# A change to a kernel

A Trainium2 kernel in raw Bass. Each change is traced through the code before it is run; then its result is given, and at the end why.

## The inputs

From the reference program:

~~~python
kernel_name = 'mk_decoder_postln_d1_seqx_r8_24f122'
~~~

The reference program's inputs, by name, type and shape:

~~~text
x: float32 [16, 128, 256]
ctx_512: float32 [16, 128, 64]
L0_attn_Wqkv_w: float32 [288, 256]
L0_attn_Wqkv_b: float32 [288]
L0_attn_out_w: float32 [256, 256]
L0_attn_out_b: float32 [256]
L0_ffn_gate_w: float32 [256, 8]
L0_ffn_base_gate_up: float32 [256, 1024]
L0_ffn_base_down: float32 [512, 256]
L0_ffn_expert_gate_up: float32 [8, 256, 1024]
L0_ffn_expert_down: float32 [8, 512, 256]
~~~

## The kernel

This version passes the check below. Parts that the changes do not touch are left out, as marked.

~~~python
from contextlib import ExitStack
import numpy as np
import concourse.bass as bass
from concourse import mybir
F32 = mybir.dt.float32
F32R = mybir.dt.float32r
BF16 = mybir.dt.bfloat16
ALU = mybir.AluOpType
ACT = mybir.ActivationFunctionType
AX = mybir.AxisListType
# ... lines 11 to 16 stand in the diff
EPS = 1e-5
# ... lines 18 to 24 stand in the diff
SLOTS = SORTED + SORTED % 2
NO_ROW = 8191
TO_128 = 1.5 * 2.0 ** 30
GROUP = 512
TILES = GROUP // P
GROUPS_FIRST = 2
RING = 3
# ... lines 32 to 35 left out
PIECES = HALF // PIECE
ROUTE_COLS = 2 * P + SLOTS + EXPERTS * EXPERTS + PICKS + 1 + EXPERTS
PE_ORDER = [
    ("s_proj", 0, 1), ("c_max", 2, 0), ("s_main", 0, 2), ("s_turn", 0, 3), ("c_max", 3, 0), ("s_res", 0, 1), ("s_main", 1, 2),
    ("c_shift", 0, 0), ("s_max", 0, 3), ("c_sum", 1, -1), ("c_main", 0, 0), ("c_out", 0, -1), ("c_main", 1, 0), ("s_sum", 0, 2),
    ("s_max", 1, 3), ("c_turn", 0, 1), ("c_main", 2, 0), ("s_qkv", 0, 4), ("s_shift", 0, 3), ("c_max", 0, 1), ("x2_logit", 0, -3),
# ... lines 42 to 65 stand in the diff
FIRST_STEP, LAST_STEP = -max(DELTAS), B - 1 - min(DELTAS)
UNROLL = 4
LOOP_FROM = 2 - min(DELTAS)
LOOP_STEPS = (B - max(DELTAS) - LOOP_FROM) // UNROLL * UNROLL
SCORE_USE = {"s_max": ("s_max_read", 2), "s_main": ("s_exp", 2), "c_max": ("c_max_read", 4), "c_main": ("c_exp", 4)}
PROB_USE = {"s_exp": ("s_summed", 1), "c_exp": ("c_summed", 2)}
SUM_USE = {"s_sum": ("s_sum_read", 1), "c_sum": ("c_sum_read", 1)}
MISC_USE = {
    "s_qkv": [("s_qkv_read", 1, 1)],
    "s_turn": [("s_q_read", 2, 1), ("s_q_read", 2, 2), ("s_k_read", 1, 1)],
# ... lines 76 to 82 stand in the diff
    "x2_turn": [("x2_read", 1, 1)],
    "x2_logit": [("x2_logit_read", 1, 1)],
}
class Seq:
    def __init__(self, off, i=None, stride=2):
        self.off, self.i, self.stride = off, i, stride
    def at(self, per, plus=0):
        v = per * self.off + plus
        return v if self.i is None else self.i * (self.stride * per) + v
    def back(self, n):
        return Seq(self.off - n, self.i, self.stride)
    @property
    def odd(self):
        return self.off % 2
    @property
    def exists(self):
        return 0 <= self.off < B if self.i is None else self.off >= 0
def wait(eng, sem, seq, per=1, upto=None):
    assert seq.i is None or seq.exists
    if seq.exists:
        eng.wait_ge(sem, seq.at(per, per if upto is None else upto))
# ... lines 104 to 110 stand in the diff
        n = self._at(stage, unit, part)
        return ((seq.off - self.uses[n][3]) * len(self.uses) + n) % self.slots
    def wait_free(self, eng, sems, stage, unit, seq, part=0):
        n = self._at(stage, unit, part)
        at = (seq.off - self.uses[n][3]) * len(self.uses) + n
        while True:
            at -= self.slots
            step, m = divmod(at, len(self.uses))
            _, _, _, delta, name, per, upto = self.uses[m]
            if step + delta < -2 * len(self.uses):
                return
            before = Seq(step + delta, seq.i, seq.stride)
            assert seq.i is None or before.exists
            if before.exists:
                eng.wait_ge(sems[name], before.at(per, upto))
                return
def rings():
    score, prob, summed, misc = [], [], [], []
    for stage, unit, delta in ACT_ORDER:
# ... lines 130 to 132 left out
    for stage, unit, delta in PE_ORDER:
        if stage in SCORE_USE:
            name, per = SCORE_USE[stage]
            score.append((stage, unit, 0, delta, name, per, unit + 1))
        if stage in SUM_USE and unit == 0:
            name, per = SUM_USE[stage]
# ... lines 139 to 145 stand in the diff
    split = nc.dram_tensor("split_w", (EXPERTS, 4 * PIECES, P, PIECE), F32, kind="Internal").ap()
    with ExitStack() as both:
        def sb(name, shape, dt=F32, scope=both):
            return scope.enter_context(nc.sbuf_tensor(name, shape, dt))
        stream = sb("stream", [P, B, D])
# ... lines 151 to 157 left out
        base_loaded = both.enter_context(nc.semaphore("base_loaded"))
        base_split = both.enter_context(nc.semaphore("base_split"))
        x2_stored = both.enter_context(nc.semaphore("x2_stored"))
        split_stored = [both.enter_context(nc.semaphore(f"split_stored{p}")) for p in range(2)]
# ... lines 162 to 166 left out
def attention(nc, x, xT, ctx, ctxT, wqkvT, bqkv, woT, bo, consts, stream, ident, eps, base_gu, base_down,
              gate_w, gate, base_hi, base_lo, base_dn, base_loaded, base_split, expert_w, split, split_stored, xT2, x2, x2_stored,
              logits):
    score_ring, prob_ring, sum_ring, misc_ring = rings()
    with ExitStack() as scope:
        def sb(name, shape, dt=F32):
            return scope.enter_context(nc.sbuf_tensor(name, shape, dt))
# ... lines 174 to 180 stand in the diff
        mask_qk, mask_kq = sb("mask_qk", [P, 4, P], BF16), sb("mask_kq", [P, 4, P], BF16)
        blk_s, blk_c = cst[:, 3 * P:3 * P + 2], cst[:, 3 * P + 2:3 * P + 6]
        neg_s, neg_c = cst[0:32, 3 * P + 6:3 * P + 14], cst[0:32, 3 * P + 14:3 * P + 22]
        raw_wqkv, raw_wo = sb("raw_wqkv", [P, 2, QKV]), sb("raw_wo", [P, 2, D])
# ... lines 185 to 194 stand in the diff
        k_s = two("k_s", [P, 2, S], F32R)
        v_s = two("v_s", [P, 32])
        max_s = sb("max_s", [P, 32])
        sumT_s = sb("sumT_s", [P, 512])
# ... lines 199 to 205 stand in the diff
        k_c = two("k_c", [P, 2, 4, S], F32R)
        v_c = two("v_c", [P, 2 * 144])
        max_c = sb("max_c", [P, 32])
        sumT_c = sb("sumT_c", [P, 512])
        rden_c = sb("rden_c", [P, 32])
        ctx_c = sb("ctx_c", [P, D])
# ... lines 212 to 231 stand in the diff
        def f32(ap):
            return ap.bitcast(F32)
        def value_places(v):
            return v[:].rearrange("p (a c) -> p a c", a=2)[:, :, 0:128].rearrange("p a (j s) -> p a j s", j=4)
        def run(eng, order, stages):
            def step(s, i=None):
                for stage, unit, delta in order:
                    seq = Seq(s + delta, i, UNROLL)
                    if seq.exists:
                        stages[stage](seq, unit)
            for s in range(FIRST_STEP, LAST_STEP + 1):
                step(s)
        def wait_loaded(eng, sems, seq, loads=1):
            v = 16 * loads * (seq.off // 2 + 1)
            eng.wait_ge(sems[seq.odd], v if seq.i is None else seq.i * (8 * loads * seq.stride) + v)
        block = scope.enter_context(nc.Block())
        @block.sync
        def _(sp):
            sp.dma_start(raw_wqkv[:], wqkvT.rearrange("(k p) n -> p k n", p=P)).then_inc(sem["weights_loaded"], 16)
            sp.dma_start(cst[:], consts[:, 0:CONST_COLS]).then_inc(sem["consts_loaded"], 16)
            sp.dma_start(b_qkv[:], bqkv.partition_broadcast(P)).then_inc(sem["weights_loaded"], 16)
            def load_wo():
                sp.dma_start(raw_wo[:], woT.rearrange("(k p) n -> p k n", p=P)).then_inc(wo_loaded, 16)
                sp.dma_start(b_o[:], bo.partition_broadcast(P)).then_inc(wo_loaded, 16)
            def load_xT(seq, unit):
                tokens = bass.ds(seq.at(S), S)
                wait(sp, sem["xT_split"], seq.back(2))
                sp.dma_start(xT_in[seq.odd][:], xT.rearrange("(k p) t -> p k t", p=P)[:, :, tokens])\
# ... lines 260 to 269 stand in the diff
                wait(sp, sem["ctx_v_set"], seq.back(2))
                sp.dma_start(ctxT_in[seq.odd][:], ctxT[:, :, tokens]).then_inc(ctx_loaded[seq.odd], 16)
                sp.dma_start(ctx_in[seq.odd][:], ctx[tokens, :]).then_inc(ctx_loaded[seq.odd], 16)
            def load_base(seq, unit):
                if seq.off == 0:
                    sp.dma_start(raw_base[:], base_gu.rearrange("(k p) n -> p k n", p=P)).then_inc(base_loaded, 16)
                    sp.dma_start(base_dn[:], base_down.rearrange("(k p) n -> p k n", p=P)).then_inc(base_loaded, 16)
                    sp.dma_start(gate[:], gate_w.rearrange("(k p) n -> p k n", p=P)).then_inc(base_loaded, 16)
            def load_w(seq, unit):
                wait(sp, sem["w_low"], seq.back(2), 3)
                sp.dma_start(raw_w[seq.odd][:], expert_w[seq.off]).then_inc(w_loaded[seq.odd], 16)
            def store_w(seq, unit):
                wait(sp, sem["w_low"], seq, 3)
                for part in range(2):
                    at = PIECES * (2 * part + seq.odd)
                    sp.dma_start(split[seq.off // 2, at:at + PIECES].rearrange("c p n -> p c n"),
                                 f32(halves[seq.odd][:, part, :]).rearrange("p (c n) -> p c n", n=PIECE)).then_inc(split_stored[seq.odd], 16)
# ... lines 287 to 293 stand in the diff
        @block.gpsimd
        def _(pool):
            for p in range(2):
                pool.memset(v_s[p][:], 0.0)
                zero = pool.memset(v_c[p][:], 0.0)
            zero.then_inc(sem["values_set"], 1)
            pool.wait_ge(sem["values_set"], 1)
            for p in range(2):
                pool.memset(v_s[p][:, HD:HD + 1], 1.0)
# ... lines 303 to 314 stand in the diff
                    pool.wait_ge(base_loaded, 48)
                if k in (0, 1):
# ... lines 317 to 329 stand in the diff
                wait(pool, sem["c_main_full"], seq.back(2), 4)
                for a in range(2):
                    ins = pool.tensor_tensor(
# ... lines 333 to 339 stand in the diff
                p = seq.odd
                wait_loaded(act, ctx_loaded, seq, 2)
                wait(act, sem["ctx_k_set"], seq.back(1))
                act.copy(k_split[:], ctxT_in[p][:]).then_inc(sem["ctx_k_hi"], 1)
            def c_values(seq, unit):
                p = seq.odd
                wait_loaded(act, ctx_loaded, seq, 2)
                wait(act, sem["c_summed"], seq.back(2), 2)
# ... lines 348 to 359 stand in the diff
                wait(act, sem["s_qkv_read"], seq)
                wait(act, sem["s_k_full"], seq.back(1))
                wait(act, sem["s_summed"], seq.back(2))
                q = qkv[:, 0:D].rearrange("p (n c) -> p n c", c=32)
                act.copy(rows_s[:, 0:8, 0:32], q)
                act.copy(rows_s[:, 0:8, 64:96], q)
                act.copy(rows_s[:, 8, 0:64].rearrange("p (r d) -> p r d", d=HD), qkv[:, D:D + HD].unsqueeze(1).broadcast_to([P, 4, HD]))
                act.copy(v_s[p][:, 0:HD], qkv[:, D + HD:QKV]).then_inc(sem["s_rows_hi"], 1)
            def s_turn(seq, unit):
                wait(act, sem["s_main_full"], seq.back(2), 2)
                for u in range(2):
                    n = misc_ring.slot("s_turn", 0, seq, u)
# ... lines 372 to 377 stand in the diff
                prob_ring.wait_free(act, sem, stage, unit, seq)
                act.activation(prob[:, m, :], scores[:, n, :], ACT.Exp, scale=scale).then_inc(sem[exped], 1)
            def s_exp(seq, unit):
                exp_unit("s_exp", "s_main", unit, seq, 2, SCALE_S, "s_main_full", "s_exp")
            def c_exp(seq, unit):
                exp_unit("c_exp", "c_main", unit, seq, 4, SCALE_X, "c_main_full", "c_exp")
            def s_read(seq, unit):
                n = sum_ring.slot("s_sum", 0, seq)
                wait(act, sem["s_summed"], seq)
                wait(act, sem["s_out_full"], seq.back(1))
                act.copy(sumT_s[:], sums[:, n, :]).then_inc(sem["s_sum_read"], 1)
            def c_read(seq, a):
                n = sum_ring.slot("c_sum", 0, seq)
                wait(act, sem["c_summed"], seq, 2)
                wait(act, sem["c_out_full"], seq.back(1))
                act.copy(sumT_c[:], sums[:, n, :]).then_inc(sem["c_sum_read"], 1)
            def s_proj(seq, unit):
                n = misc_ring.slot("s_proj", 0, seq)
                wait(act, sem["s_ctx_full"], seq)
                wait(act, sem["s_res_full"], seq.back(1))
                act.copy(ctxT_hi[:], misc[:, n, 0:2 * S].rearrange("p (k t) -> p k t", k=2)).then_inc(sem["s_ctx_hi"], 1)
# ... lines 399 to 410 left out
            def c_log(seq, unit):
# ... lines 412 to 414 left out
            def c_rows(seq, unit):
                wait(act, sem["x1_set"], seq)
                wait(act, sem["c_q_full"], seq.back(1), 2)
                for part in (0, 2):
                    for a in range(2):
                        ins = act.copy(
# ... lines 421 to 423 left out
            def c_turn(seq, unit):
# ... lines 425 to 430 left out
            def w_high(seq, unit):
                p, n = seq.odd, HALF // 2
                wait_loaded(act, w_loaded, seq)
                if unit == 0 and seq.off >= 2:
                    wait_loaded(act, split_stored, seq.back(2), 2)
                act.copy(halves[p][:, 0, n * unit:n * unit + n], raw_w[p][:, n * unit:n * unit + n]).then_inc(sem["w_high"], 1)
            def x2_logit(seq, unit):
                n = misc_ring.slot("x2_logit", 0, seq)
                wait(act, sem["x2_logit"], seq)
                act.copy(logits[:, seq.off, :], misc[:, n, 0:EXPERTS]).then_inc(sem["x2_logit_read"], 1)
            def x2_read(seq, unit):
                n = misc_ring.slot("x2_turn", 0, seq)
                wait(act, sem["x2_turned"], seq)
                act.copy(xT2[:, :, S * seq.off:S * seq.off + S], misc[:, n, 0:2 * S].rearrange("p (k t) -> p k t", k=2))\
                    .then_inc(sem["x2_read"], 1)
            act.preload_act_table_set("natural_log_exp_and_others")
            act.wait_ge(sem["weights_loaded"], 32)
# ... lines 448 to 454 stand in the diff
        def _(dve):
            dve.memset(max_s[:], 0.0)
            dve.memset(eps[:], EPS).then_inc(sem["tables"], 1)
            dve.wait_ge(sem["consts_loaded"], 16)
            dve.tensor_copy(ident_r[:], cst[:, 0:P]).then_inc(sem["tables"], 1)
            dve.wait_ge(sem["w_hi"], 1)
            dve.tensor_tensor(wqkv_lo[:], raw_wqkv[:], f32(wqkv_hi[:]), ALU.subtract).then_inc(sem["w_split"], 1)
# ... lines 462 to 465 left out
            for p in range(2):
                dve.tensor_copy(k_s[p][96:128], blk_s[96:128].unsqueeze(2).broadcast_to([32, 2, S]))
                for a in range(2):
                    ins = dve.tensor_copy(k_c[p][96:128, a], blk_c[96:128].unsqueeze(2).broadcast_to([32, 4, S]))
            ins.then_inc(sem["tables"], 1)
            def s_bias(seq, unit):
                n = misc_ring.slot("s_qkv", 0, seq)
                wait(dve, sem["s_qkv_full"], seq)
                wait(dve, sem["s_rows_lo"], seq.back(1))
                dve.tensor_tensor(qkv[:], misc[:, n, 0:QKV], b_qkv[:], ALU.add).then_inc(sem["s_qkv_read"], 1)
            def s_rows(seq, unit):
                wait(dve, sem["s_rows_hi"], seq)
                dve.tensor_tensor(rows_s[:, 0:8, 32:64], qkv[:, 0:D].rearrange("p (n c) -> p n c", c=32),
                                  f32(rows_s[:, 0:8, 0:32]), ALU.subtract)
                dve.tensor_tensor(rows_s[:, 8, 64:96].rearrange("p (r d) -> p r d", d=HD),
# ... lines 481 to 492 stand in the diff
                if unit == 0:
                    wait(dve, sem[shifted], seq.back(1))
                dve.tensor_reduce(out_[:, 8 * unit:8 * unit + 8], scores[:, n, :].rearrange("p (h k) -> p h k", k=S),
                                  AX.X, ALU.max).then_inc(sem[read], 1)
            def s_max(seq, unit):
                row_max("s_max", unit, seq, 2, "s_max_full", "s_max_read", max_s, "s_shift_full")
            def c_max(seq, unit):
                row_max("c_max", unit, seq, 4, "c_max_full", "c_max_read", max_c, "c_shift_full")
            def shift_rows(stage, seq, q, neg, full, read):
                n = misc_ring.slot(stage, 0, seq)
                wait(dve, sem[full], seq)
                dve.tensor_tensor(q[seq.odd][96:128], misc[0:32, n, 0:S].unsqueeze(1).broadcast_to([32, 8, S]),
                                  neg.unsqueeze(2).broadcast_to([32, 8, S]), ALU.mult).then_inc(sem[read], 1)
            def s_shift(seq, unit):
                shift_rows("s_shift", seq, q_s, neg_s, "s_shift_full", "s_shift_read")
            def c_shift(seq, unit):
                shift_rows("c_shift", seq, q_c, neg_c, "c_shift_full", "c_shift_read")
            def s_den(seq, unit):
                n = misc_ring.slot("s_out", 0, seq)
                wait(dve, sem["s_out_full"], seq)
                wait(dve, sem["s_ctx"], seq.back(1))
                dve.reciprocal(rden_s[:], misc[:, n, :].rearrange("p (m s) -> p m s", s=32)[:, :, HD:HD + 1].squeeze(2))\
                    .then_inc(sem["s_den_set"], 1)
            def s_out(seq, unit):
                n = misc_ring.slot("s_out", 0, seq)
                part = misc[:, n, :].rearrange("p (i h b s) -> p i h b s", i=4, h=2, b=2)
                wait(dve, sem["s_den_set"], seq)
                wait(dve, sem["s_ctx_full"], seq.back(2))
                for g in range(2):
                    ins = dve.tensor_tensor(ctx_s[seq.odd][:, P * g:P * g + P].rearrange("p (i b d) -> p i b d", i=4, b=2),
                                            part[:, :, g, :, 0:HD],
                                            rden_s[:].rearrange("p (i h b) -> p i h b", i=4, h=2)[:, :, g, :].unsqueeze(3)
                                            .broadcast_to([P, 4, 2, HD]), ALU.mult)
                ins.then_inc(sem["s_ctx"], 1)
            def s_proj(seq, unit):
                n = misc_ring.slot("s_proj", 0, seq)
# ... lines 529 to 555 stand in the diff
                dve.memset(norm[k]["t"][:, 0:1], 0.0)
                dve.bn_aggr(norm[k]["mv"][:], norm[k]["stats"][:]).then_inc(sem[f"{k}_mv"], 1)
            def newton(k, seq, unit):
                r, t, mv, done = norm[k]["r"], norm[k]["t"], norm[k]["mv"], sem[f"{k}_newton"]
                if unit == 0:
                    wait(dve, sem[f"{k}_rsqrt0"], seq)
# ... lines 562 to 582 stand in the diff
                dve.tensor_tensor(k_split[64:96], ctxT_in[p][64:96], f32(k_split[64:96]), ALU.subtract).then_inc(sem["ctx_k_lo"], 1)
            def c_rows(seq, unit):
                wait(dve, sem["c_rows_hi"], seq)
                for a in range(2):
                    ins = dve.tensor_tensor(
# ... lines 588 to 590 left out
                ins.then_inc(sem["c_rows_lo"], 1)
            def w_low(seq, third):
                p, n = seq.odd, HALF // 3
                if third == 0:
                    wait(dve, sem["w_high"], seq, 2)
                dve.tensor_tensor(halves[p][:, 1, n * third:n * third + n], raw_w[p][:, n * third:n * third + n],
                                  f32(halves[p][:, 0, n * third:n * third + n]), ALU.subtract).then_inc(sem["w_low"], 1)
            def c_den(seq, unit):
# ... lines 599 to 603 left out
            def c_out(seq, unit):
                n = misc_ring.slot("c_out", 0, seq)
                part = misc[:, n, :].rearrange("p (g j a s) -> p g j a s", g=4, j=4, a=2)
                wait(dve, sem["c_den_set"], seq)
                wait(dve, sem["c_res"], seq.back(1))
                for a in range(2):
                    ins = dve.tensor_tensor(
                        ctx_c[:, P * a:P * a + P].rearrange("p (j g d) -> p g j d", j=4, g=4), part[:, :, :, a, 0:XD],
                        rden_c[:].rearrange("p (g j a) -> p g j a", g=4, j=4)[:, :, :, a].unsqueeze(3).broadcast_to([P, 4, 4, XD]),
                        ALU.mult)
                ins.then_inc(sem["c_ctx"], 1)
            def c_res(seq, unit):
                wait(dve, sem["c_ctx"], seq)
# ... lines 617 to 631 stand in the diff
            def three(out_, a_hi, a_lo, w_hi, w_lo, first, last):
                pe.matmul(out_, a_hi, w_hi, start=first, stop=False)
# ... lines 634 to 640 stand in the diff
                    mm = three(misc[:, n, 0:QKV], xT_hi[p][:, k, :], xT_lo[p][:, k, :], wqkv_hi[:, k, :], wqkv_lo[:, k, :],
                               k == 0, k == 1)
                mm.then_inc(sem["s_qkv_full"], 1)
            def s_turn(seq, unit):
                wait(pe, sem["s_rows_lo"], seq)
                if seq.i is None and seq.off == 0:
                    pe.wait_ge(sem["tables"], 3)
                for u in range(2):
                    n = misc_ring.slot("s_turn", 0, seq, u)
                    misc_ring.wait_free(pe, sem, "s_turn", 0, seq, u)
                    for j in range(4):
                        mm = pe.transpose(misc[0:96, n, S * j:S * j + S].bitcast(F32R), rows_s[:, 4 * u + j, :], ident_r[:])
                    mm.then_inc(sem["s_q_full"], 1)
                n = misc_ring.slot("s_turn", 0, seq, 2)
                misc_ring.wait_free(pe, sem, "s_turn", 0, seq, 2)
                pe.transpose(misc[0:96, n, 0:S].bitcast(F32R), rows_s[:, 8, :], ident_r[:]).then_inc(sem["s_k_full"], 1)
            def s_max(seq, unit):
                p, n = seq.odd, score_ring.slot("s_max", unit, seq)
                wait(pe, sem["s_q_read"], seq, 2, unit + 1)
                wait(pe, sem["s_k_read"], seq)
                score_ring.wait_free(pe, sem, "s_max", unit, seq)
                for bank in range(2):
                    at = 512 * bank
# ... lines 664 to 673 left out
            def s_shift(seq, unit):
                shift("s_shift", seq, max_s, "s_max_read", 2, "s_shift_full")
            def c_shift(seq, unit):
                shift("c_shift", seq, max_c, "c_max_read", 4, "c_shift_full")
            def s_main(seq, b):
# ... lines 679 to 681 left out
                for bank in range(2):
                    at = 512 * bank
# ... lines 684 to 686 left out
                mm.then_inc(sem["s_main_full"], 1)
            def s_sum(seq, unit):
                p, n = seq.odd, sum_ring.slot("s_sum", 0, seq)
                wait(pe, sem["s_exp"], seq, 2)
                wait(pe, sem["s_rows_hi"], seq)
                sum_ring.wait_free(pe, sem, "s_sum", 0, seq)
                for h in range(2):
                    for b in range(2):
                        at = 64 * h + 32 * b
# ... lines 696 to 698 left out
            def turn_sums(stage, seq, unit, source, read, full):
                n = misc_ring.slot(stage, unit, seq)
                wait(pe, sem[read], seq)
                misc_ring.wait_free(pe, sem, stage, unit, seq)
# ... lines 703 to 705 left out
            def s_out(seq, b):
                turn_sums("s_out", seq, b, sumT_s, "s_sum_read", "s_out_full")
            def c_out(seq, a):
                turn_sums("c_out", seq, a, sumT_c, "c_sum_read", "c_out_full")
            def s_proj(seq, unit):
                n = misc_ring.slot("s_proj", 0, seq)
                wait(pe, sem["s_ctx"], seq)
                misc_ring.wait_free(pe, sem, "s_proj", 0, seq)
                for k in range(2):
# ... lines 715 to 729 stand in the diff
                    n = misc_ring.slot("c_turn", 0, seq, u)
                    misc_ring.wait_free(pe, sem, "c_turn", 0, seq, u)
                    for j in range(4):
                        mm = pe.transpose(misc[0:96, n, S * j:S * j + S].bitcast(F32R), rows_c[:, 4 * u + j, :], ident_r[:])
                    mm.then_inc(sem["c_q_full"], 1)
            def c_max(seq, unit):
# ... lines 736 to 738 left out
                score_ring.wait_free(pe, sem, "c_max", unit, seq)
# ... lines 740 to 753 left out
                wait(pe, sem["c_exp"], seq, 4, 2 * a + 2)
# ... lines 755 to 764 left out
                wait(pe, sem["x2_set"], seq)
# ... lines 766 to 771 left out
                wait(pe, sem["x2_read"], seq)
# ... lines 773 to 779 left out
            run(pe, PE_ORDER, dict(s_qkv=s_qkv, s_turn=s_turn, s_max=s_max, s_shift=s_shift, s_main=s_main, s_sum=s_sum, s_out=s_out,
                         s_proj=s_proj, s_res=s_res, c_turn=c_turn, c_max=c_max, c_shift=c_shift, c_main=c_main,
                         c_sum=c_sum, c_out=c_out, x2_turn=x2_turn, x2_logit=x2_logit))
def experts(nc, split, split_stored, routing, x2, x2_stored, shared, stream, xT2, eps, ident, logits, base_hi, base_lo, base_dn,
            base_loaded, base_split, out):
    with ExitStack() as scope:
        def sb(name, shape, dt=F32):
            return scope.enter_context(nc.sbuf_tensor(name, shape, dt))
        def two(name, shape, dt=F32):
            return [sb(f"{name}{p}", shape, dt) for p in range(2)]
        def three(name, shape, dt=F32):
            return [sb(f"{name}{p}", shape, dt) for p in range(3)]
# ... lines 792 to 800 left out
        cst = sb("route_cst", [P, ROUTE_COLS])
        earlier = cst[:, 0:P]
        lanes = cst[:, P:2 * P]
        starts = cst[:, 2 * P:2 * P + SLOTS]
        at = 2 * P + SLOTS
        before = cst[:, at:at + EXPERTS * EXPERTS].rearrange("p (n m) -> p n m", m=EXPERTS)
# ... lines 807 to 832 left out
        slot = {n: sb(f"found_{n}", [P, SLOTS]) for n in "lane id none".split()}
# ... lines 834 to 838 left out
        stats, mv = sb("stats", [P, B, 6]), sb("mv", [P, B, 2])
# ... lines 840 to 843 left out
        sem = {n: scope.enter_context(nc.semaphore("b_" + n)) for n in names}
# ... lines 845 to 851 left out
        uses = sum(base_uses[:GROUPS_FIRST], []) + [("sorted", j, 0) for j in range(SORTED)] + sum(base_uses[GROUPS_FIRST:], [])
        outs = [("base", t) for t in range(TILES * GROUPS_FIRST)] + [("sorted", j) for j in range(SORTED)] +\
            [("base", t) for t in range(TILES * GROUPS_FIRST, B)]
        FIRST_OUTS = TILES * GROUPS_FIRST
# ... lines 856 to 869 left out
        def f32(ap):
            return ap.bitcast(F32)
# ... lines 872 to 876 left out
        def _(sp):
# ... lines 878 to 888 left out
            for e in range(RING, EXPERTS):
                done = sp.value_load(free_after[0:1, e - RING:e - RING + 1], min_val=FIRST_OUTS, max_val=FIRST_OUTS + SORTED)
# ... lines 891 to 938 left out
        def _(act):
# ... lines 940 to 982 left out
            for n, (a, b) in enumerate(NORM_PARTS):
# ... lines 984 to 988 left out
                for t in range(a, HALVES[n]):
                    ins = act.activation(stream[:, t, :], stream[:, t, :], ACT.Identity, bias=shift[:, t:t + 1], scale=rstd[:, t:t + 1])
# ... lines 991 to 993 left out
        def _(dve):
# ... lines 995 to 1107 left out
                        .then_inc(sem["summed"], 1)
                    dve.wait_ge(sem["summed"], CHOICES * t + c + 1)
# ... lines 1110 to 1115 left out
            def variance(n):
                a, b = NORM_PARTS[n]
                dve.wait_ge(sem["aggr"], b)
                for t in range(a, b):
                    ins = dve.bn_aggr(mv[:, t, :], stats[:, t, :])
# ... lines 1121 to 1130 left out
            def scale(n, a, b):
                for t in range(a, b):
                    ins = dve.tensor_scalar(stream[:, t, :], stream[:, t, :], mv[:, t, 0:1], rstd[:, t:t + 1], ALU.subtract, ALU.mult)
# ... lines 1134 to 1205 left out
        def _(pe):
# ... lines 1207 to 1232 left out
            def base_half(g, c, h):
                u, at = use_of("base", g, c), INNER * h + P * c
# ... lines 1235 to 1296 left out
            def outer(j):
                o = outs.index(("sorted", j))
                into = y_bank(o)
                def w(part, c):
                    at = 2 * INNER + D * (c % 2)
# ... lines 1302 to 1345 left out
def constants():
# ... lines 1347 to 1351 left out
    at = 3 * P
    for b in range(2):
        c[:, at + b] = np.where(r < 96, r % 32 // HD == b, (r < 96 + HEADS) & (r % 2 == b))
    for j in range(4):
        c[:, at + 2 + j] = np.where(r < 96, r % 32 // XD == j, r % 4 == j)
# ... lines 1357 to 1362 stand in the diff
    parts = [
        (p[:, None] < p[None, :]),
        np.tile(p, (P, 1)),
        np.tile(P * np.arange(SLOTS), (P, 1)),
# ... lines 1367 to 1395 left out
~~~

## The check

Each version is built for the chip and then run in the instruction-level simulator with its race detector on. The run must end, and the outputs must be finite and agree with the reference within bounds. A version can fail by a data race, a semaphore race, a deadlock, NaN or inf, wrong values, a read of memory that it has not written, or a refusal by the build. The simulator fills memory that was never written with NaN and refuses most reads of bytes that still belong to an earlier tile. The race detector takes semaphore waits and drains, with what follows from them, as order. Queue order serves between TensorE's matmuls and transposes, except in the row-tile case below; on another engine it does not order a compute instruction's write after an earlier compute instruction's read, whatever the distance. It also counts as data races, when nothing orders them, two engines on one PSUM bank and 32-partition quadrant, reads included; two matmuls from different row tiles of one tiling mode into one bank and quadrant; and two Pool instructions in which different Q7 cores both read or both write the same 16 partitions, the cores being counted from each operand's start partition. A wait on an engine's compute instruction covers its earlier compute instructions. Most reads of SBUF or PSUM bytes last written under another tensor's name are refused, padding included.

## Change 1, to the kernel above

~~~diff
--- before.py
+++ after.py
@@ -11,6 +11,7 @@
 B, S, D = 16, 128, 256
 HEADS, HD = 16, 16
 XKV, XG, XD = 8, 4, 8
+XT_BUFS = 4
 INNER, EXPERTS = 512, 8
 P = 128
 QKV = D + 2 * HD
@@ -18,7 +19,7 @@
 MASKED = -1e30
 SCALE_S = float(HD) ** -0.5
 SCALE_X = float(XD) ** -0.5
-CONST_COLS = 3 * P + 22
+CONST_COLS = 4 * P + 22
 CHOICES = 2
 PICKS = CHOICES * B
 SORTED = (CHOICES * B * S + EXPERTS * (P - 1)) // P
@@ -42,24 +43,23 @@
     ("c_sum", 0, 0), ("c_main", 3, 0), ("s_out", 0, 2), ("x2_turn", 0, -2), ("c_max", 1, 1),
 ]
 ACT_ORDER = [
-    ("s_proj", 0, 1), ("x2_read", 0, -3), ("c_values", 0, 0), ("s_turn", 0, 3), ("s_exp", 0, 2), ("c_log", 0, -2),
+    ("s_proj", 0, 1), ("x2_read", 0, -3), ("c_values", 0, 0), ("s_turn", 0, 3), ("s_keys", 0, 3), ("s_exp", 0, 2), ("c_log", 0, -2),
     ("c_rsqrt", 0, -2), ("s_split", 0, 4), ("s_exp", 1, 2), ("s_log", 0, 1), ("s_rsqrt", 0, 1), ("c_keys", 0, 2),
-    ("c_read", 0, -1), ("c_exp", 0, 0), ("c_rows", 0, 1), ("c_exp", 1, 0), ("c_turn", 0, 1), ("c_exp", 2, 0), ("w_high", 0, 2),
+    ("c_read", 0, -1), ("c_exp", 0, 0), ("s_ln", 0, 1), ("c_rows", 0, 1), ("c_exp", 1, 0), ("c_turn", 0, 1), ("c_exp", 2, 0), ("c_ln", 0, -2), ("w_high", 0, 2),
     ("s_read", 0, 2), ("x2_logit", 0, -3), ("w_high", 1, 2), ("s_rows", 0, 4), ("c_exp", 3, 0),
 ]
 DVE_ORDER = [
     ("w_low", 2, 0), ("s_den", 0, 1), ("s_out", 0, 1), ("c_max", 1, 0), ("s_rows", 0, 3), ("s_proj", 0, 1), ("c_max", 2, 0),
-    ("c_stats", 0, -2), ("c_keys", 0, 1), ("s_turn", 0, 3), ("c_aggr", 0, -2), ("c_max", 3, 0), ("s_res", 0, 1),
-    ("c_newton", 0, -2), ("s_stats", 0, 1), ("c_newton", 1, -2), ("s_aggr", 0, 1), ("c_shift", 0, 0), ("s_newton", 0, 1),
-    ("s_max", 0, 3), ("s_newton", 1, 1), ("c_newton", 2, -2), ("s_newton", 2, 1), ("s_ln", 0, 1), ("w_low", 0, 1),
-    ("c_den", 0, -1), ("c_ln", 0, -2), ("c_rows", 0, 1), ("c_out", 0, -1), ("s_max", 1, 3), ("c_res", 0, -1), ("w_low", 1, 1),
+    ("c_stats", 0, -2), ("c_keys", 0, 1), ("c_aggr", 0, -2), ("c_max", 3, 0),     ("c_newton", 0, -2), ("s_stats", 0, 1), ("c_newton", 1, -2), ("s_aggr", 0, 1), ("c_shift", 0, 0), ("s_newton", 0, 1),
+    ("s_max", 0, 3), ("s_newton", 1, 1), ("c_newton", 2, -2), ("s_newton", 2, 1), ("s_newton", 3, 1), ("w_low", 0, 1),
+    ("c_den", 0, -1), ("c_newton", 3, -2), ("c_rows", 0, 1), ("c_out", 0, -1), ("s_max", 1, 3), ("c_res", 0, -1), ("w_low", 1, 1),
     ("s_bias", 0, 4), ("s_shift", 0, 3), ("c_max", 0, 1),
 ]
 POOL_ORDER = [
-    ("base_split", 0, -3), ("c_keys", 0, -2), ("x_bias", 0, -1), ("s_split", 0, 1),
+    ("base_split", 0, -3), ("c_keys", 0, -2), ("s_split", 0, 1),
 ]
 SP_ORDER = [
-    ("load_xT", 0, 4), ("load_ctx", 0, 2), ("load_base", 0, 2), ("load_x", 0, 2), ("store_w", 0, 0), ("load_w", 0, 3),
+    ("load_xT", 0, 4), ("load_ctx", 0, 2), ("load_base", 0, 2), ("store_w", 0, 0), ("load_w", 0, 3),
     ("store_x2", 0, -2),
 ]
 DELTAS = [d for order in (PE_ORDER, ACT_ORDER, DVE_ORDER, POOL_ORDER, SP_ORDER) for _, _, d in order]
@@ -76,7 +76,6 @@
     "s_shift": [("s_shift_read", 1, 1)],
     "s_out": [("s_ctx", 1, 1)],
     "s_proj": [("s_ctx_read", 1, 1)],
-    "s_res": [("s_res_read", 1, 1)],
     "c_turn": [("c_q_read", 2, 1), ("c_q_read", 2, 2)],
     "c_shift": [("c_shift_read", 1, 1)],
     "c_out": [("c_ctx", 1, 1)],
@@ -104,7 +103,7 @@
 class Ring:
     def __init__(self, slots, uses):
         self.slots, self.uses = slots, uses
-        assert 2 * len(uses) % slots == 0
+        assert slots > 0
     def _at(self, stage, unit, part):
         return next(n for n, u in enumerate(self.uses) if u[:3] == (stage, unit, part))
     def slot(self, stage, unit, seq, part=0):
@@ -139,7 +138,7 @@
             summed.append((stage, unit, 0, delta, name, per, 1))
         for part, (name, per, upto) in enumerate(MISC_USE.get(stage, [])):
             misc.append((stage, unit, part, delta, name, per, unit + 1 if upto is None else upto))
-    return Ring(2, score), Ring(4, prob), Ring(2, summed), Ring(2, misc)
+    return Ring(2, score), Ring(4, prob), Ring(1, summed), Ring(2, misc)
 def decoder_layer(nc, x, xT, ctx, ctxT, wqkvT, bqkv, woT, bo, gate_w, base_gu, base_down, expert_w, consts, routing, out):
     x2 = nc.dram_tensor("x2", (B * S, D), F32, kind="Internal").ap()
     shared = nc.dram_tensor("chosen_y", (CHOICES * B * S, D), F32, kind="Internal").ap()
@@ -174,7 +173,8 @@
         def two(name, shape, dt=F32):
             return [sb(f"{name}{p}", shape, dt) for p in range(2)]
         scores = scope.enter_context(nc.psum_tensor("scores", [P, 2, 1024], F32))
-        sums = scope.enter_context(nc.psum_tensor("sums", [P, 2, 512], F32))
+        sums = scope.enter_context(nc.psum_tensor("sums", [P, 1, 512], F32))
+        pre1 = scope.enter_context(nc.psum_tensor("pre1", [P, 512], F32))
         misc = scope.enter_context(nc.psum_tensor("misc", [P, 2, 512], F32))
         cst = sb("cst", [P, CONST_COLS])
         ident_r, ident_b = sb("ident_r", [P, P], F32R), sb("ident_b", [P, P], BF16)
@@ -185,10 +185,10 @@
         wqkv_hi, wqkv_lo = sb("wqkv_hi", [P, 2, QKV], F32R), sb("wqkv_lo", [P, 2, QKV], F32R)
         wo_hi, wo_lo = sb("wo_hi", [P, 2, D], F32R), sb("wo_lo", [P, 2, D], F32R)
         b_qkv, b_o = sb("b_qkv", [P, QKV]), sb("b_o", [P, D])
-        xT_in, x_in = two("xT_in", [P, 2, S]), two("x_in", [P, D])
+        b_o_rows, two_rows = sb("b_o_rows", [P, D], F32R), sb("two_rows", [P, P], F32R)
+        xT_in = two("xT_in", [P, 2, S])
         ctxT_in, ctx_in = two("ctxT_in", [96, 2, S]), two("ctx_in", [P, XKV * XD])
-        xT_hi, xT_lo = two("xT_hi", [P, 2, S], F32R), two("xT_lo", [P, 2, S], F32R)
-        x_bias = two("x_bias", [P, D])
+        xT_hi, xT_lo = ([sb(f"{n}{p}", [P, 2, S], F32R) for p in range(XT_BUFS)] for n in ("xT_hi", "xT_lo"))
         qkv = sb("qkv", [P, QKV])
         rows_s = sb("rows_s", [P, 9, 96], F32R)
         q_s = two("q_s", [P, 8, S], F32R)
@@ -199,7 +199,7 @@
         rden_s = sb("rden_s", [P, 16])
         ctx_s = two("ctx_s", [P, D])
         ctxT_hi, ctxT_lo = sb("ctxT_hi", [P, 2, S], F32R), sb("ctxT_lo", [P, 2, S], F32R)
-        pre1, x1 = two("pre1_", [P, D]), [sb(f"x1_{p}", [P, D]) for p in range(UNROLL)]
+        x1 = [sb(f"x1_{p}", [P, D]) for p in range(UNROLL)]
         rows_c = sb("rows_c", [P, 8, 96], F32R)
         q_c = two("q_c", [P, 8, S], F32R)
         k_split = sb("k_split", [96, 2, S], F32R)
@@ -212,20 +212,19 @@
         pre2 = two("pre2_", [P, D])
         prob = sb("prob", [P, 4, 1024])
         norm = {k: dict(stats=sb(f"stats_{k}", [P, 6]), mv=sb(f"mv_{k}", [P, 2]), ln=sb(f"ln_{k}", [P, 1]),
-                        r=sb(f"r_{k}", [P, 1]), t=sb(f"t_{k}", [P, 3])) for k in "sc"}
+                        r=sb(f"r_{k}", [P, 1]), t=sb(f"t_{k}", [P, 4])) for k in "sc"}
         raw_base = sb("raw_base", [P, 2, 2 * INNER])
         raw_w, halves = two("raw_w", [P, HALF]), two("halves", [P, 2, HALF], F32R)
         names = """w_high w_low x2_turned x2_read x2_logit x2_logit_read base_high consts_loaded weights_loaded w_hi w_split wo_split tables values_set
-            xT_hi_set xT_split x_biased s_qkv_full s_qkv_read s_rows_hi s_rows_lo s_q_full s_q_read s_k_full s_k_read
+            xT_hi_set xT_split s_qkv_full s_qkv_read s_rows_hi s_rows_lo s_q_full s_q_read s_k_full s_k_read
             s_max_full s_max_read s_shift_full s_shift_read s_main_full s_exp s_summed s_sum_read
-            s_out_full s_den_set s_ctx s_ctx_full s_ctx_hi s_ctx_read s_res_full s_res_read s_stats s_mv s_ln s_rsqrt0
+            s_out_full s_den_set s_ctx s_ctx_full s_ctx_hi s_ctx_read s_res_full s_stats s_mv s_ln s_rsqrt0
             s_newton x1_set
             ctx_k_hi ctx_k_lo ctx_k_set ctx_v_set c_rows_hi c_rows_lo c_q_full c_q_read c_max_full c_max_read c_shift_full
             c_shift_read c_main_full c_exp c_summed c_sum_read c_out_full c_den_set c_ctx c_res
             c_stats c_mv c_ln c_rsqrt0 c_newton x2_set""".split()
         sem = {n: scope.enter_context(nc.semaphore(n)) for n in names}
         xT_loaded = [scope.enter_context(nc.semaphore(f"xT_loaded{p}")) for p in range(2)]
-        x_loaded = [scope.enter_context(nc.semaphore(f"x_loaded{p}")) for p in range(2)]
         ctx_loaded = [scope.enter_context(nc.semaphore(f"ctx_loaded{p}")) for p in range(2)]
         w_loaded = [scope.enter_context(nc.semaphore(f"w_loaded{p}")) for p in range(2)]
         wo_loaded = scope.enter_context(nc.semaphore("wo_loaded"))
@@ -260,10 +259,6 @@
                     .then_inc(xT_loaded[seq.odd], 16)
                 if seq.i is None and seq.off == 0:
                     load_wo()
-            def load_x(seq, unit):
-                tokens = bass.ds(seq.at(S), S)
-                wait(sp, sem["x_biased"], seq.back(2))
-                sp.dma_start(x_in[seq.odd][:], x[tokens, :]).then_inc(x_loaded[seq.odd], 16)
             def load_ctx(seq, unit):
                 tokens = bass.ds(seq.at(S), S)
                 wait(sp, sem["ctx_k_lo"], seq.back(2))
@@ -287,7 +282,7 @@
             def store_x2(seq, unit):
                 wait(sp, sem["x2_set"], seq)
                 sp.dma_start(x2[S * seq.off:S * seq.off + S, :], stream[:, seq.off, :]).then_inc(x2_stored, 16)
-            run(sp, SP_ORDER, dict(load_xT=load_xT, load_x=load_x, load_ctx=load_ctx, load_base=load_base, load_w=load_w, store_w=store_w,
+            run(sp, SP_ORDER, dict(load_xT=load_xT, load_ctx=load_ctx, load_base=load_base, load_w=load_w, store_w=store_w,
                                    store_x2=store_x2))
             for p in range(2):
                 sp.wait_ge(split_stored[p], 32 * EXPERTS)
@@ -303,12 +298,13 @@
                 one = pool.memset(value_places(v_c[p])[:, :, :, XD:XD + 1], 1.0)
             one.then_inc(sem["values_set"], 1)
             def s_split(seq, unit):
-                p = seq.odd
+                n = seq.off % XT_BUFS
                 wait(pool, sem["xT_hi_set"], seq)
-                pool.tensor_tensor(xT_lo[p][:], xT_in[p][:], f32(xT_hi[p][:]), ALU.subtract).then_inc(sem["xT_split"], 1)
+                pool.tensor_tensor(xT_lo[n][:], xT_in[seq.odd][:], f32(xT_hi[n][:]), ALU.subtract).then_inc(sem["xT_split"], 1)
                 if seq.i is None and seq.off == 0:
                     pool.wait_ge(sem["w_hi"], 2)
-                    pool.tensor_tensor(wo_lo[:], raw_wo[:], f32(wo_hi[:]), ALU.subtract).then_inc(sem["wo_split"], 1)
+                    pool.tensor_tensor(wo_lo[:], raw_wo[:], f32(wo_hi[:]), ALU.subtract)
+                    pool.tensor_tensor(b_o_rows[64:P], b_o[64:P], f32(b_o_rows[64:P]), ALU.subtract).then_inc(sem["wo_split"], 1)
             def split_base(seq, unit):
                 k = seq.off - 1
                 if k == 0:
@@ -317,13 +313,6 @@
                     pool.tensor_copy(base_hi[:, k, :], raw_base[:, k, :]).then_inc(sem["base_high"], 1)
                     pool.wait_ge(sem["base_high"], k + 1)
                     pool.tensor_tensor(base_lo[:, k, :], raw_base[:, k, :], f32(base_hi[:, k, :]), ALU.subtract).then_inc(base_split, 1)
-            def bias(seq, unit):
-                p = seq.odd
-                wait_loaded(pool, x_loaded, seq)
-                if seq.i is None and seq.off == 0:
-                    pool.wait_ge(wo_loaded, 32)
-                wait(pool, sem["s_res_read"], seq.back(2))
-                pool.tensor_tensor(x_bias[p][:], x_in[p][:], b_o[:], ALU.add).then_inc(sem["x_biased"], 1)
             def c_keys(seq, unit):
                 p = seq.odd
                 wait(pool, sem["ctx_k_lo"], seq)
@@ -333,7 +322,7 @@
                         k_c[p][0:96, a], f32(k_split[:, a, :]).unsqueeze(1).broadcast_to([96, 4, S]),
                         blk_c[0:96].unsqueeze(2).broadcast_to([96, 4, S]), ALU.mult)
                 ins.then_inc(sem["ctx_k_set"], 1)
-            run(pool, POOL_ORDER, dict(s_split=s_split, x_bias=bias, c_keys=c_keys, base_split=split_base))
+            run(pool, POOL_ORDER, dict(s_split=s_split, c_keys=c_keys, base_split=split_base))
         @block.scalar
         def _(act):
             def c_keys(seq, unit):
@@ -348,12 +337,14 @@
                 act.copy(value_places(v_c[p])[:, :, :, 0:XD],
                          ctx_in[p][:].rearrange("p (a j d) -> p a j d", a=2, j=4)).then_inc(sem["ctx_v_set"], 1)
             def s_split(seq, unit):
-                p = seq.odd
                 wait_loaded(act, xT_loaded, seq)
-                wait(act, sem["s_qkv_full"], seq.back(2))
-                act.copy(xT_hi[p][:], xT_in[p][:]).then_inc(sem["xT_hi_set"], 1)
+                wait(act, sem["s_res_full"], seq.back(XT_BUFS))
+                act.copy(xT_hi[seq.off % XT_BUFS][:], xT_in[seq.odd][:]).then_inc(sem["xT_hi_set"], 1)
                 if seq.i is None and seq.off == 0:
                     act.wait_ge(wo_loaded, 32)
+                    act.wait_ge(sem["consts_loaded"], 16)
+                    act.copy(two_rows[:], cst[:, 3 * P + 22:])
+                    act.copy(b_o_rows[:], b_o[:])
                     act.copy(wo_hi[:], raw_wo[:]).then_inc(sem["w_hi"], 1)
             def s_rows(seq, unit):
                 p = seq.odd
@@ -372,6 +363,24 @@
                     wait(act, sem["s_q_full"], seq, 2, u + 1)
                     act.copy(q_s[seq.odd][0:96, 4 * u:4 * u + 4, :], misc[0:96, n, :].rearrange("p (n t) -> p n t", n=4))\
                         .then_inc(sem["s_q_read"], 1)
+            def s_keys(seq, unit):
+                n = misc_ring.slot("s_turn", 0, seq, 2)
+                wait(act, sem["s_k_full"], seq)
+                wait(act, sem["s_main_full"], seq.back(2), 2)
+                for b in range(2):
+                    ins = act.activation(k_s[seq.odd][0:96, b, :], misc[0:96, n, 0:S], ACT.Identity, scale=blk_s[0:96, b:b + 1])
+                ins.then_inc(sem["s_k_read"], 1)
+            def normalize(k, out_, pre):
+                t = norm[k]["t"]
+                return act.activation(out_, pre, ACT.Identity, bias=t[:, 3:4], scale=t[:, 2:3])
+            def s_ln(seq, unit):
+                wait(act, sem["s_newton"], seq, 4)
+                if seq.off >= UNROLL:
+                    wait(act, sem["c_res"], seq.back(UNROLL))
+                normalize("s", x1[seq.off % UNROLL][:], pre1[:, 0:D]).then_inc(sem["x1_set"], 1)
+            def c_ln(seq, unit):
+                wait(act, sem["c_newton"], seq, 4)
+                normalize("c", stream[:, seq.off, :], pre2[seq.odd][:]).then_inc(sem["x2_set"], 1)
             def exp_unit(stage, scores_stage, unit, seq, per, scale, full, exped):
                 n, m = score_ring.slot(scores_stage, unit, seq), prob_ring.slot(stage, unit, seq)
                 wait(act, sem[full], seq, per, unit + 1)
@@ -448,7 +457,7 @@
             act.copy(wqkv_hi[:], raw_wqkv[:]).then_inc(sem["w_hi"], 1)
             act.wait_ge(sem["tables"], 1)
             act.wait_ge(sem["values_set"], 2)
-            run(act, ACT_ORDER, dict(s_split=s_split, s_rows=s_rows, s_turn=s_turn, s_exp=s_exp, s_read=s_read,
+            run(act, ACT_ORDER, dict(s_keys=s_keys, s_ln=s_ln, c_ln=c_ln, s_split=s_split, s_rows=s_rows, s_turn=s_turn, s_exp=s_exp, s_read=s_read,
                                      s_proj=s_proj, s_log=s_log, s_rsqrt=s_rsqrt, c_keys=c_keys, c_values=c_values, c_rows=c_rows,
                                      c_turn=c_turn, c_exp=c_exp, c_read=c_read, c_log=c_log, c_rsqrt=c_rsqrt, x2_read=x2_read, w_high=w_high, x2_logit=x2_logit))
         @block.vector
@@ -481,12 +490,6 @@
                                   qkv[:, D:D + HD].unsqueeze(1).broadcast_to([P, 2, HD]),
                                   f32(rows_s[:, 8, 0:32]).rearrange("p (r d) -> p r d", d=HD), ALU.subtract)\
                     .then_inc(sem["s_rows_lo"], 1)
-            def s_turn(seq, unit):
-                n = misc_ring.slot("s_turn", 0, seq, 2)
-                wait(dve, sem["s_k_full"], seq)
-                wait(dve, sem["s_main_full"], seq.back(2), 2)
-                dve.tensor_tensor(k_s[seq.odd][0:96], misc[0:96, n, 0:S].unsqueeze(1).broadcast_to([96, 2, S]),
-                                  blk_s[0:96].unsqueeze(2).broadcast_to([96, 2, S]), ALU.mult).then_inc(sem["s_k_read"], 1)
             def row_max(stage, unit, seq, per, full, read, out_, shifted):
                 n = score_ring.slot(stage, unit, seq)
                 wait(dve, sem[full], seq, per, unit + 1)
@@ -529,27 +532,21 @@
                 wait(dve, sem["s_ctx_hi"], seq)
                 dve.tensor_tensor(ctxT_lo[:], misc[:, n, 0:2 * S].rearrange("p (k t) -> p k t", k=2), f32(ctxT_hi[:]),
                                   ALU.subtract).then_inc(sem["s_ctx_read"], 1)
-            def s_res(seq, unit):
-                n = misc_ring.slot("s_res", 0, seq)
+            def s_stats(seq, unit):
                 wait(dve, sem["s_res_full"], seq)
-                wait(dve, sem["x_biased"], seq)
-                wait(dve, sem["x1_set"], seq.back(2))
-                dve.tensor_tensor(pre1[seq.odd][:], misc[:, n, 0:D], x_bias[seq.odd][:], ALU.add).then_inc(sem["s_res_read"], 1)
-            def s_stats(seq, unit):
-                wait(dve, sem["s_res_read"], seq)
-                stats("s", seq, pre1[seq.odd])
+                stats("s", seq, pre1[:, 0:D])
             def c_stats(seq, unit):
                 wait(dve, sem["c_res"], seq)
-                stats("c", seq, pre2[seq.odd])
+                stats("c", seq, pre2[seq.odd][:])
             def stats(k, seq, pre):
                 wait(dve, sem[f"{k}_mv"], seq.back(1))
-                dve.bn_stats(norm[k]["stats"][:], pre[:]).then_inc(sem[f"{k}_stats"], 1)
+                dve.bn_stats(norm[k]["stats"][:], pre).then_inc(sem[f"{k}_stats"], 1)
             def s_aggr(seq, unit):
                 mean_var("s", seq)
             def c_aggr(seq, unit):
                 mean_var("c", seq)
             def mean_var(k, seq):
-                wait(dve, sem[f"{k}_newton"], seq.back(1), 3)
+                wait(dve, sem[f"{k}_newton"], seq.back(1), 4)
                 wait(dve, sem[f"{k}_ln"], seq.back(1))
                 wait(dve, sem["x1_set" if k == "s" else "x2_set"], seq.back(1))
                 wait(dve, sem[f"{k}_stats"], seq)
@@ -562,21 +559,18 @@
                     wait(dve, sem["x1_set" if k == "s" else "x2_set"], seq.back(1))
                     dve.tensor_scalar(t[:, 0:1], mv[:, 1:2], EPS, r[:], ALU.add, ALU.mult).then_inc(done, 1)
                 elif unit == 1:
-                    wait(dve, done, seq, 3, 1)
+                    wait(dve, done, seq, 4, 1)
                     dve.tensor_scalar(t[:, 1:2], t[:, 0:1], r[:], -0.5, ALU.mult, ALU.mult).then_inc(done, 1)
+                elif unit == 2:
+                    wait(dve, done, seq, 4, 2)
+                    dve.scalar_tensor_tensor(t[:, 2:3], t[:, 1:2], 1.5, r[:], ALU.add, ALU.mult).then_inc(done, 1)
                 else:
-                    wait(dve, done, seq, 3, 2)
-                    dve.scalar_tensor_tensor(t[:, 2:3], t[:, 1:2], 1.5, r[:], ALU.add, ALU.mult).then_inc(done, 1)
+                    wait(dve, done, seq, 4, 3)
+                    dve.tensor_scalar(t[:, 3:4], mv[:, 0:1], t[:, 2:3], -1.0, ALU.mult, ALU.mult).then_inc(done, 1)
             def s_newton(seq, unit):
                 newton("s", seq, unit)
             def c_newton(seq, unit):
                 newton("c", seq, unit)
-            def s_ln(seq, unit):
-                wait(dve, sem["s_newton"], seq, 3)
-                if seq.i is not None or seq.off >= UNROLL:
-                    wait(dve, sem["c_res"], seq.back(UNROLL))
-                dve.tensor_scalar(x1[seq.off % UNROLL][:], pre1[seq.odd][:], norm["s"]["mv"][:, 0:1], norm["s"]["t"][:, 2:3],
-                                  ALU.subtract, ALU.mult).then_inc(sem["x1_set"], 1)
             def c_keys(seq, unit):
                 p = seq.odd
                 wait(dve, sem["ctx_k_hi"], seq)
@@ -617,15 +611,11 @@
                 wait(dve, sem["x1_set"], seq)
                 wait(dve, sem["x2_set"], seq.back(2))
                 dve.tensor_tensor(pre2[seq.odd][:], ctx_c[:], x1[seq.off % UNROLL][:], ALU.add).then_inc(sem["c_res"], 1)
-            def c_ln(seq, unit):
-                wait(dve, sem["c_newton"], seq, 3)
-                dve.tensor_scalar(stream[:, bass.ds(seq.at(1), 1), :].squeeze(1), pre2[seq.odd][:], norm["c"]["mv"][:, 0:1],
-                                  norm["c"]["t"][:, 2:3], ALU.subtract, ALU.mult).then_inc(sem["x2_set"], 1)
             dve.wait_ge(sem["values_set"], 2)
             dve.wait_ge(sem["weights_loaded"], 32)
-            run(dve, DVE_ORDER, dict(s_bias=s_bias, s_rows=s_rows, s_turn=s_turn, s_max=s_max, s_shift=s_shift, s_out=s_out,
-                                     s_proj=s_proj, s_res=s_res, s_ln=s_ln, c_keys=c_keys, c_rows=c_rows, c_max=c_max,
-                                     c_shift=c_shift, c_out=c_out, c_res=c_res, c_ln=c_ln, s_den=s_den, c_den=c_den, s_stats=s_stats,
+            run(dve, DVE_ORDER, dict(s_bias=s_bias, s_rows=s_rows, s_max=s_max, s_shift=s_shift, s_out=s_out,
+                                     s_proj=s_proj, c_keys=c_keys, c_rows=c_rows, c_max=c_max,
+                                     c_shift=c_shift, c_out=c_out, c_res=c_res, s_den=s_den, c_den=c_den, s_stats=s_stats,
                                      c_stats=c_stats, s_aggr=s_aggr, c_aggr=c_aggr, s_newton=s_newton, c_newton=c_newton, w_low=w_low))
         @block.tensor
         def _(pe):
@@ -634,7 +624,7 @@
                 pe.matmul(out_, a_hi, w_lo, start=False, stop=False)
                 return pe.matmul(out_, a_lo, w_hi, start=False, stop=last)
             def s_qkv(seq, unit):
-                p, n = seq.odd, misc_ring.slot("s_qkv", 0, seq)
+                p, n = seq.off % XT_BUFS, misc_ring.slot("s_qkv", 0, seq)
                 wait(pe, sem["xT_split"], seq)
                 misc_ring.wait_free(pe, sem, "s_qkv", 0, seq)
                 for k in range(2):
@@ -715,15 +705,17 @@
                     mm = pe.transpose(misc[:, n, S * k:S * k + S], ctx_s[seq.odd][:, P * k:P * k + P], ident[:])
                 mm.then_inc(sem["s_ctx_full"], 1)
             def s_res(seq, unit):
-                n = misc_ring.slot("s_res", 0, seq)
+                xn = seq.off % XT_BUFS
                 wait(pe, sem["s_ctx_read"], seq)
-                if seq.i is None and seq.off == 0:
+                if seq.off == 0:
                     pe.wait_ge(sem["wo_split"], 1)
-                misc_ring.wait_free(pe, sem, "s_res", 0, seq)
+                wait(pe, sem["x1_set"], seq.back(1))
                 for k in range(2):
-                    mm = three(misc[:, n, 0:D], ctxT_hi[:, k, :], ctxT_lo[:, k, :], wo_hi[:, k, :], wo_lo[:, k, :],
-                               k == 0, k == 1)
-                mm.then_inc(sem["s_res_full"], 1)
+                    three(pre1[:, 0:D], ctxT_hi[:, k, :], ctxT_lo[:, k, :], wo_hi[:, k, :], wo_lo[:, k, :], k == 0, False)
+                for k in range(2):
+                    for part in (xT_hi, xT_lo):
+                        pe.matmul(pre1[:, P * k:P * k + P], part[xn][:, k, :], ident_r[:], start=False, stop=False)
+                pe.matmul(pre1[:, 0:D], two_rows[:], b_o_rows[:], start=False, stop=True).then_inc(sem["s_res_full"], 1)
             def c_turn(seq, unit):
                 wait(pe, sem["c_rows_lo"], seq)
                 for u in range(2):
@@ -1357,6 +1349,7 @@
     for n in range(8):
         c[0:32, at + 6 + n] = -1.0 * ((r[:32] < HEADS) & (r[:32] // 2 == n))
         c[0:32, at + 14 + n] = -1.0 * (r[:32] // 4 == n)
+    c[[0, 64], at + 22:] = 1.0
     return c
 def routing_constants():
     p, e = np.arange(P), np.arange(EXPERTS)
~~~

### Trace

1. The diff, hunk by hunk.
- `XT_BUFS = 4`; `CONST_COLS` grows by 128 columns, filled by `c[[0, 64], at + 22:] = 1.0`.
- Orders: ACT gains `s_keys`, `s_ln`, `c_ln`. DVE loses `s_turn`, `s_res`, `s_ln`, `c_ln` and gains Newton unit 3. Pool loses `x_bias`, SP loses `load_x`.
- `MISC_USE` loses `s_res`; the ring assert is relaxed; the sum ring has 1 slot.
- PSUM: `sums` one bank, new `pre1` one bank.
- SBUF: new `b_o_rows`, `two_rows` (F32R); `xT_hi`/`xT_lo` four deep; `t` has 4 columns.
- Pool `s_split`: adds a subtract on `b_o_rows[64:P]`, which now carries `wo_split`.
- ACT `s_split`: waits on `s_res_full` back 4; copies `two_rows`, `b_o_rows`.
- DVE: `s_stats` reads PSUM `pre1`; Newton counts go from 3 to 4.
- PE `s_res`: projection, residual and bias accumulate in `pre1`.

2. PSUM banks: `scores` 2×1024×4 B = 4 banks, `sums` 1, `pre1` 1, `misc` 2. That is 8 of 8, which fits.

3. Bias operands. ACT at seq 0 waits `wo_loaded` 32 and `consts_loaded` 16, copies `two_rows` (columns 406 to 534, 128 wide) and `b_o_rows`, then `wo_hi` with `.then_inc(sem["w_hi"], 1)`, reaching 2.
- Pool's `pool.wait_ge(sem["w_hi"], 2)` covers those earlier copies.
- The Pool subtract has all three operands starting at partition 64, so each Q7 core stays on its own partitions. The previous Pool instruction touches `wo_lo`, `raw_wo`, `wo_hi`, no shared tensor.
- PE waits `wo_split` 1 at seq 0, which covers both Pool subtracts. Rows 0 and 64 of `two_rows` select hi and lo, summing to `b_o`.

4. `xT_hi`/`xT_lo`, slot n%4. Readers are PE `s_qkv(n)` and `s_res(n)`. ACT `s_split(5)` writes slot 1 after `s_res_full >= 2`, the last matmul of `s_res(1)`, and `s_qkv(1)` is earlier on PE. Pool follows through `xT_hi_set`.
- Cycle question: ACT `s_split` at step s (seq s+4) needs `s_res(s)`, which PE issues at step s−1. It points backwards.
- First trips: `back(4)` does not exist for seq 0 to 3, each of which has a fresh slot. Seq 15 waits `s_res_full >= 12`.

5. `pre1` bank: PE write, DVE read, ACT read.
- DVE `s_stats(n)` waits `s_res_full(n)`.
- ACT `s_ln(n)` waits `s_newton >= 4n+4`, a later DVE instruction than `bn_stats(n)`, so the two readers never overlap.
- PE `s_res(n+1)` waits `x1_set >= n+1`, raised by that ACT read, which follows the DVE read.
- Accumulation: `first_mm` sits on the first matmul only, writing columns 0:256 on all quadrants. The Trainium skill, "PSUM — Partial Sum Buffer", says later matmuls add where the bit is set. The identity matmuls give `xT[:, k, :].T`, tokens by features P·k to P·k+128, which is the residual.

6. Removed blocks and their waits.
- DVE `s_res` waited `x1_set` back 2, for the old SBUF `pre1`; step 5 has its replacement.
- `s_ln` keeps `c_res` back 4 for the `x1` slot.
- `c_ln` on ACT reads `pre2[odd]`; `c_res` still waits `x2_set` back 2.
- ACT `c_rows` has `wait(act, sem["x1_set"], seq)`, now a same-engine wait directly after `s_ln`, valid.
- Does the old `x1_set(n)` on DVE imply that `x1` slot readers on ACT were done? `c_rows(n-4)` reads on ACT before `c_res(n-4)` through the c chain (`c_rows_hi` to `c_ctx`), so the write at n stays ordered.

7. Norm state `t`, `mv`. Increments per sequence are 4; waits 4n+1, 4n+2, 4n+3 chain units 1 to 3. Unit 3 reads `mv[:, 0:1]` and `t[:, 2:3]` as two fp32 pointers-and-input in SBUF, legal. `mean_var(n+1)` waits `newton >= 4n+4` and `x1_set`/`x2_set` back 1 before `memset(t[:, 0:1])` and `bn_aggr`, so ACT's reads of `t[:, 2:4]` precede the next writes. The value is pre·r − mean·r.

8. Misc ring, now 12 uses in PE order: s_proj 0, s_turn 1,2,3, c_shift 4, c_out 5, c_turn 6,7, s_qkv 8, s_shift 9, x2_logit 10, s_out 11, x2_turn 12. That count is 13, so it was 14 before, and 13 is odd.
- `slot` is (step·13 + n) % 2, which alternates per step; `wait_free` goes back 2 positions and skips uses that do not exist. All steps are unrolled (`i=None`), so both stay consistent.
- The bank of use 3 (keys) is reused by use 5, which waits `s_k_read`, now raised by the second ACT activation, covering the first.
- The bank of `s_proj` (0) is reused by use 2 after `s_ctx_read`.

9. `s_keys` on ACT. It waits `s_k_full` and `s_main_full` back 2, and PE `s_max` waits `s_k_read`. Its scale `blk_s[0:96, b:b+1]` comes from `cst`; ACT waited `consts_loaded` at step −4, and `s_keys(0)` is at step −3. Its bank: the prior ACT copies read uses 1 and 2; PE writes use 3 in use 1's bank after `s_q_read` 1. No other engine reads it.

10. Deadlock question, steady step s.
- ACT `s_keys(s+3)` needs PE `s_turn`, whose part 2 needs the ACT `s_turn` copy just before. PE part 1 needs DVE `s_proj(s+1)`, which needs ACT `s_proj`, first in the step.
- ACT `s_ln(s+1)` needs DVE `s_newton` 3, behind `c_shift(s)` and `s_max(0, s+3)`. PE `s_max(0)` needs `s_k_read` and a score slot freed by `s_exp`, both earlier on ACT than `s_ln`. PE `c_shift` needs use 2 read by ACT `s_turn`.
- ACT `c_exp(0)` before `s_ln` needs PE `c_main(0)`, after `c_sum(1, s−1)`, and DVE `c_shift`, which is before Newton 3.
- ACT `c_ln(s−2)` needs DVE `c_newton` 3, behind `c_den(s−1)`, which needs PE `c_out`, which needs ACT `c_read`, earlier than `c_ln`. DVE `w_low(0, s+1)` needs `w_high(s+1)` from step s−1.
- PE `x2_turn(s−2)` at the step's end needs `c_ln`, which depends on nothing later on PE.

11. One-slot sum ring: uses are `s_sum` and `c_sum(0)`. Unit 1 of the same sequence runs in the next step at delta −1, so the bank is held from `c_sum(0, s)` until `c_read(s)` in step s+1.
- `s_sum(s+3)` at step s+1 waits `c_sum_read(s)`, raised by ACT `c_read` after `c_sum(1, s)`, which is earlier on PE. Met.
- `c_sum(0, s)` waits `s_sum_read(s+2)`, ACT `s_read`, after `c_exp(2)`, `c_ln`, `w_high`. `c_exp(2)` needs `c_main(2)`, before `c_sum(0)`. `c_ln` was shown free in step 10.
- First trips: `s_sum(0)` at step −2 and `s_sum(1)`: `wait_free` skips the missing c use and waits `s_sum_read(0)`.
- Last: `c_sum(0, 15)` skips missing s uses and waits `c_sum_read(14)`, ACT step 15.
- The body of PE `c_sum` is left out.

12. SBUF growth per partition: +4 KiB (xT), +1.5 KiB (bias rows), +0.5 KiB (`cst`), −6 KiB (`x_in`, `x_bias`, `pre1_`): about zero.

13. Weighing. No race, cycle or unwritten read followed from the printed lines. The riskiest new access is the shared `pre1` bank, closed by `wait(pe, sem["x1_set"], seq.back(1))` and `wait(act, sem["s_newton"], seq, 4)`. The residual risks lie in omitted bodies. The version is expected to pass.

Verdict before the run: it passes the check (chance of passing: 72 in 100).

### Result

The version failed with a data race.

~~~text
RaceCondition: Serialization hazard (Pool instruction with Q7 core 4 reading SBUF partitions 64-79 then Pool instruction with Q7 core 0 reading SBUF partitions 64-79): the earlier instruction is Pool instruction #15 and engine Pool is only synchronized with Pool instructions through #12 when the current instruction issues; two Q7 cores both reading, or both writing, the same 16 SBUF partitions at the same time can corrupt data and hang the Pool engine (seen on trn2 hardware). Make the Pool engine wait for the earlier instruction's completion before it issues the current one.
Earlier instruction:
I-276 :  PL TensorTensor wait:S[w_hi]>=2 out=[dt.float32r@wo_lo_set:[[512, 128], [1, 512]]] in=[dt.float32@raw_wo_set:[[512, 128], [1, 512]], dt.float32@wo_hi_set:[[512, 128], [1, 512]]] op=AluOpType.subtract 
Current instruction:
I-277 :  PL TensorTensor out=[dt.float32r@b_o_rows_set+16384:[[256, 64], [1, 256]]] in=[dt.float32@b_o_set+16384:[[256, 64], [1, 256]], dt.float32@b_o_rows_set+16384:[[256, 64], [1, 256]]] op=AluOpType.subtract  update:S[wo_split]++1
~~~

## Trying a fix

The message names two reads of partitions 64-79. I-276, the `wo_lo` subtract, starts at partition 0, so its core 4 reads them; I-277, the `b_o_rows[64:P]` subtract, starts at 64, so its core 0 does. Cores are counted from the start partition, which step 3 ignored. The change put the instructions together with no wait: Pool is synchronized through #12 and the earlier one is #15. The same slip follows: `s_split` of sequence 1 starts at 0, and its `xT_hi_set` wait says nothing of I-277. A repair can make Pool wait for completion on both sides of the offset subtract. `wo_split` can count both, so `s_res` must then wait for 2. Starting at partition 0 instead would destroy the hi row 0. The other printed Pool operands start at 0.

~~~diff
--- before.py
+++ after.py
@@ -304,6 +304,8 @@
                 if seq.i is None and seq.off == 0:
                     pool.wait_ge(sem["w_hi"], 2)
-                    pool.tensor_tensor(wo_lo[:], raw_wo[:], f32(wo_hi[:]), ALU.subtract)
+                    pool.tensor_tensor(wo_lo[:], raw_wo[:], f32(wo_hi[:]), ALU.subtract).then_inc(sem["wo_split"], 1)
+                    pool.wait_ge(sem["wo_split"], 1)
                     pool.tensor_tensor(b_o_rows[64:P], b_o[64:P], f32(b_o_rows[64:P]), ALU.subtract).then_inc(sem["wo_split"], 1)
+                    pool.wait_ge(sem["wo_split"], 2)
             def split_base(seq, unit):
                 k = seq.off - 1
@@ -709,5 +711,5 @@
                 wait(pe, sem["s_ctx_read"], seq)
                 if seq.off == 0:
-                    pe.wait_ge(sem["wo_split"], 1)
+                    pe.wait_ge(sem["wo_split"], 2)
                 wait(pe, sem["x1_set"], seq.back(1))
                 for k in range(2):
~~~

The first wait orders I-276 before I-277, and the second orders I-277 before the next full-height Pool instruction. Pool issues each increment before waiting for it, so no cycle arises, and the second increment comes after the first wait. PE waits for the final count of 2. No memory is added. The remaining risk is a fault that this early stop hid, in the one-slot sum ring, the 13-use misc ring or left-out waits on the Newton counts; a pass is likelier. Chance of passing: 77 in 100.

The patched version passed the check.

The run confirms that the two completion waits and the count of 2 in `s_res` clear the message with no second fault behind it; no chip run was made. The patch cures the fault. It gives up only the overlap of the `b_o_rows` subtract with the Pool instruction on either side, once, at sequence 0. The second wait was not tested alone, so the run does not prove that the check needs it.

## Why change 1 failed

The check's text decides the case: Q7 cores are counted from each operand's start partition, and two cores must not both read the same 16 partitions unordered, whatever tensors they read. `pool.wait_ge(sem["w_hi"], 2)` orders Pool after ScalarE's copies and what ScalarE had waited for, not after Pool's own `wo_lo` subtract, which comes after that wait. Before the change the `wo_lo` subtract had no printed Pool neighbour starting at partition 64.

The message reports corruption and hangs seen on trn2. The Trainium skill, "GPSIMD Engine Reference", agrees that consecutive Pool instructions are no barrier. The runs were in the simulator, so what this pair does on a chip was not observed.

The trace in hindsight. Step 3 went wrong: "all three operands starting at partition 64, so each Q7 core stays on its own partitions. The previous Pool instruction touches `wo_lo`, `raw_wo`, `wo_hi`, no shared tensor." It assumed a fixed core-to-partition map and that only a shared tensor conflicts. The step also never looked at the Pool instruction after the new subtract.

The same step's "`wo_split` 1 ... covers both Pool subtracts" orders TensorE after both, not the subtracts against each other; in the patched version the count is 2.

Step 4's list of readers leaves out Pool's `s_split`, which reads `xT_hi`. PE `s_qkv` waits for `xT_split`, so that read too is ordered before the slot is written again. Step 8 opens with 12 misc uses and recounts 13; 13 is right. Step 10's "a score slot freed by `s_exp`" is also false: in `PE_ORDER` the score use two before `s_max` unit 0 is `c_max` unit 3, so the slot is freed by `c_max_read` on VectorE, which stands earlier there and leaves the no-deadlock conclusion unchanged. Step 13's "No race" followed from step 3's error. The trace named no second fault, and the patched version showed none.

To carry over. When a change adds or moves a Pool instruction, or drops a wait between two, number the Q7 cores from the start partition of each operand and compare them with every Pool instruction, before or after, that no wait covering the earlier one's completion separates from it, whatever tensors they touch. Where different cores both read or both write the same 16 partitions, the later instruction needs an order after the earlier one's completion, by a wait or an explicit drain, or by what follows from one.
